# A change to a kernel

A Trainium2 kernel in raw Bass. Each change is traced through the code before it is run; then its result is given, and at the end why.

## The kernel

This version passes the check below. Parts that the changes do not touch are left out, as marked.

~~~python
import concourse.bass as bass
from concourse import mybir
from contextlib import ExitStack
import numpy as np
F32 = mybir.dt.float32
BF16 = mybir.dt.bfloat16
U32 = mybir.dt.uint32
ACT = mybir.ActivationFunctionType
ALU = mybir.AluOpType
AX = mybir.AxisListType.X
BATCH, SEQ, DIM = 32, 64, 256
TOKENS = BATCH * SEQ
P = 128
TILES = TOKENS // P
TG = 4
GROUPS = TILES // TG
GTOK = TG * P
# ... lines 18 to 22 left out
NGRP, TOPG, TOP0 = 4, 2, 4
E1, I1, TOP1 = 8, 1024, 2
# ... lines 25 to 46 left out
class Count:
    primed, base = False, 0
    def __init__(self, es, nc, name, per=1, step=1):
        self.sem, self.per, self.step = es.enter_context(nc.semaphore(name)), per, step
# ... lines 51 to 53 left out
class Banks:
# ... lines 55 to 63 left out
    def done(self, i):
        engine = self.uses[i][1]
# ... lines 66 to 76 left out
PAIRS = TILES // 2
PTOK = 2 * P
RG = 4
def pair_tiles(p):
    return slice(2 * p, 2 * p + 2)
def row_scores(nc, S, still, moving, pair_in_group):
    for t in range(2):
        for m in range(KC):
            for r in range(RG):
                rows = slice(32 * r, 32 * r + 32)
# ... lines 87 to 92 left out
def layer0(nc, es, io, fx):
    PJ, SB, OB = fx.PJ, fx.SB, fx.OB
    X, XTA = fx.X, fx.XT
    ROUNDS = PAIRS + 2
# ... lines 97 to 100 left out
    fill = {(i, s): [] for i in range(-1, ROUNDS) for s in range(4)}
# ... lines 102 to 142 left out
    def sem(name):
        return es.enter_context(nc.semaphore("l0_" + name))
# ... lines 145 to 147 left out
    ld_x, ld_xt, ld_c = (count(n, step=16) for n in ("ld_x", "ld_xt", "ld_c"))
# ... lines 149 to 156 left out
    with ExitStack() as mem:
        def sb(name, shape):
            return mem.enter_context(nc.sbuf_tensor("l0_" + name, shape, F32))
# ... lines 160 to 174 left out
        W, WX, WT = sb("W", [P, RG, 4 * P]), sb("WX", [P, RG, 4 * P]), sb("WT", [P, RG, 4, P])
        O, OT, O2, OT2 = sb("O", [P, 2, DIM]), sb("OT", [P, KC, PTOK]), sb("O2", [P, 2, DIM]), sb("OT2", [P, KC, PTOK])
        XT = sb("XT", [P, KC, PTOK])
# ... lines 178 to 182 left out
        with nc.Block() as block:
            @block.sync
            def _(sp):
# ... lines 186 to 189 left out
                def load(g):
                    if g:
                        pj.wait_full(sp, ("la_v", g - 1, 1))
                    sp.dma_start(XTIN[:], io["xT"][:, g * GTOK:(g + 1) * GTOK].rearrange(
                        "(m p) t -> p m t", p=P)).then_inc(ld_xt.sem, 16)
                    if g:
                        pj.wait_full(sp, ("xa_v", g - 1, 1))
                    sp.dma_start(CT[:], io["cT"][:, g * GTOK:(g + 1) * GTOK].rearrange(
                        "(m p) t -> p m t", p=P)).then_inc(ld_c.sem, 16)
                    sp.dma_start(X[:, g * TG:(g + 1) * TG, :], io["x"][g * GTOK:(g + 1) * GTOK, :].rearrange(
                        "(t p) d -> p t d", p=P)).then_inc(ld_x.sem, 16)
# ... lines 201 to 215 left out
            def _(pool):
# ... lines 217 to 219 left out
                for b in range(2):
                    for a in range(2):
                        half = slice(a * SEQ, (a + 1) * SEQ)
# ... lines 223 to 225 left out
                own = fx.pool_steps
# ... lines 227 to 268 left out
            def _(act):
# ... lines 270 to 303 left out
                def exps(j, which):
                    act.wait_ge(q_root.sem, q_root.at(j))
                    for r in which:
                        act.wait_ge(xs_used.sem, xs_used.at(j, r))
                        for t in range(2):
                            part = WX[:, r, t * PTOK:(t + 1) * PTOK]
# ... lines 310 to 351 left out
            def _(dve):
                own = fx.dve_steps
# ... lines 354 to 374 left out
                def inputs(i, s):
                    for use in fill[i, s]:
# ... lines 377 to 388 left out
                        elif name == "la_v":
                            both = slice(2 * n, 2 * n + 2)
                            for s in range(PER):
                                half = slice(s * SEQ, (s + 1) * SEQ)
# ... lines 393 to 403 left out
                        else:
                            for a in range(2):
                                half = slice(a * SEQ, (a + 1) * SEQ)
# ... lines 407 to 412 left out
                def outputs(p, full, done, to, extra):
                    for t in range(2):
# ... lines 415 to 422 left out
                        nc.vector.tensor_tensor(to(t), got[:, :, :, 0:16],
                                                sums.unsqueeze(3).broadcast_to([P, 8, 2, 16]),
                                                ALU.mult).then_inc(done.sem, 1)
# ... lines 426 to 437 left out
                def apply(p, n, rooted, done):
                    dve.wait_ge(rooted.sem, rooted.at(p))
                    for t in range(2):
                        x = X[:, 2 * p + t, :]
                        nc.vector.tensor_scalar(x, x, mv[:, n, t, 0:1], rs[:, n, t:t + 1], ALU.subtract,
                                                ALU.mult).then_inc(done.sem, 1)
# ... lines 444 to 453 left out
                for i in range(ROUNDS):
# ... lines 455 to 478 left out
                    if la(i):
                        if i % 2 == 0:
                            dve.wait_ge(ld_x.sem, ld_x.at(i // 2))
# ... lines 482 to 498 left out
            def _(pe):
# ... lines 500 to 587 left out
                for i in range(ROUNDS):
# ... lines 589 to 598 left out
                    if xa(i):
# ... lines 600 to 605 left out
                        row_scores(nc, SB, lambda rows, m, t, s: QX[rows, m, t * P + s * SEQ:t * P + (s + 1) * SEQ],
                                   lambda rows, m, seq: KX[rows, gx % 2, m, seq], j % 2).then_inc(xs_full.sem, 1)
# ... lines 608 to 686 left out
class Route:
    def __init__(self, es, nc, mem, kept, x, e, k, groups, slot_tiles, steps):
# ... lines 689 to 694 left out
        self.slot = sb("slot", [P, TILES, e])
# ... lines 696 to 703 left out
        self.past, self.own, self.low, self.lim = (sb(n, [P, e]) for n in ("past", "own", "low", "lim"))
        self.need, self.key, self.exp, self.rank, self.after = (sb(n, [P, 1]) for n in
                                                                ("need", "key", "exp", "rank", "after"))
# ... lines 707 to 709 left out
        self.tslot, self.texp, self.tneed = (self.table[:, i, :] for i in range(3))
# ... lines 711 to 714 left out
        self.placed = sem("placed")
# ... lines 716 to 719 left out
    def on_pe(self, nc, pe, before, ones, rank_bank, total_bank):
# ... lines 721 to 724 left out
        nc.tensor.matmul(total_bank[:, 0:n], ones[:], flat, start=True, stop=True).then_inc(self.counted, 1)
# ... lines 726 to 733 left out
    def on_dve(self, nc, dve, logits, tri, last_first, thresholds, rank_bank, total_bank, meanwhile=None):
# ... lines 735 to 789 left out
        count, slots = self.upto[:, TILES - 1, :], dst[:, pad:]
# ... lines 791 to 810 left out
        v.tensor_copy(self.pos[:], self.posf[:]).then_inc(self.placed, 1)
    def order_on_dve(self, nc, dve, slot_no, ident, tile_row, key_bank, table_bank, fill=None, fills=((), ())):
# ... lines 813 to 843 left out
        for i in fills[1]:
            fill(i)
        dve.wait_ge(self.counted, 3)
        v.tensor_copy(self.table[:].rearrange("p i n -> p (i n)"), table_bank[:, 0:3 * n]).then_inc(self.placed, 1)
    def order_on_pe(self, nc, pe, ones, key_bank, table_bank, between=None):
        pe.wait_ge(self.steps.sem, self.key_step)
        nc.tensor.matmul(key_bank[:, 0:P], ones[:], self.diag[:], start=True, stop=True).then_inc(self.counted, 1)
        if between:
            between()
# ... lines 853 to 859 stand in the diff
        do(dve, v.tensor_tensor(c, self.upto, each(self.low[:]), ALU.is_gt))
        do(dve, v.tensor_tensor(c, c, each(self.own[:]), ALU.mult))
        do(dve, v.tensor_reduce(self.req[:], c, AX, ALU.add))
# ... lines 863 to 884 stand in the diff
                step(i * 4 + b, b, None)
        if visit:
            visit()
        done = at
    for j in range(n - PEEL, n):
        step(j, j % 4, n - 1 - j)
# ... lines 891 to 904 stand in the diff
    own(pool, nc.gpsimd.tensor_tensor(x, x, rows[:, 0], ALU.add))
    own(pool, nc.gpsimd.tensor_tensor(x, x, rows[:, 1], ALU.add))
def moe0(nc, es, io, fx):
    NT = fx.NS0
# ... lines 909 to 914 stand in the diff
        def sem(name):
            return es.enter_context(nc.semaphore("m0_" + name))
        r = Route(es, nc, mem, (fx.pos0, fx.wt0), "r0_", E0, TOP0, NGRP, NT, fx.dve_steps)
        W13 = sb("W13", [P, KC, E0, IW])
        W2A, W2B = sb("W2A", [P, E0, DIM]), sb("W2B", [P, E0, DIM])
        S13, S2 = sb("S13", [P, KC, 2, SC * P]), sb("S2", [P, SC, DIM])
        GS, US, HS_T = sb("GS", [P, 2, GTOK]), sb("US", [P, 2, GTOK]), sb("HS", [P, 2, SC, GTOK])
        Z = sb("Z", [P, TILES, DIM])
        XG, XGT = sb("XG", [P, 4, DIM]), sb("XGT", [P, 2, KC * P])
        SG, H, HT = sb("SG", [P, 2, I0]), sb("H", [P, 2, I0]), sb("HT", [P, 2, 2, P])
        Y = sb("Y", [P, 2, DIM])
        BT, BH, BU, BY = fx.PJ, fx.SB[0:2], fx.SB[2:4], fx.OB
        ld_sh, ld_w, padded = sem("ld_sh"), sem("ld_w"), sem("padded")
        sh_full, sh_used, sh_h = sem("sh_full"), sem("sh_used"), sem("sh_h")
        z_full, z_used = sem("z_full"), sem("z_used")
        sent, in_place, z_added = [sem(f"sent{b}") for b in range(2)], sem("in_place"), sem("z_added")
        slots, rows_out = (x.rearrange("(s p) d -> p s d", p=P) for x in (fx.xs, fx.ys))
        ld_x = [sem(f"ld_x{b}") for b in range(4)]
        t_full, t_used = sem("t_full"), sem("t_used")
# ... lines 934 to 937 left out
        due, gathered = sem("due"), [sem(f"gathered{b}") for b in range(2)]
        with nc.Block() as block:
            @block.sync
            def _(sp):
# ... lines 942 to 950 left out
                    sp.dma_start(S2[lo:lo + n, c, :], io["w2"][at:at + n, E0 + e, :]).then_inc(ld_sh, 16)
                for m in range(KC):
                    sp.dma_start(W13[:, m], io["w13"][m, :, 0:E0, :]).then_inc(ld_w, 16)
                sp.dma_start(W2A[:], io["w2"][0:P, 0:E0, :]).then_inc(ld_w, 16)
# ... lines 955 to 973 stand in the diff
            @block.gpsimd
            def _(pool):
                nc.gpsimd.memset(S13[:, :, :, HS:], 0.0)
                nc.gpsimd.memset(S2[:, SC - 1, :], 0.0).then_inc(padded, 1)
                nc.gpsimd.memset(HT[:], 0.0)
                nc.gpsimd.memset(W2B[:], 0.0).then_inc(padded, 1)
                for n in range(POOL_GATES):
                    g, c = divmod(n, SC)
# ... lines 982 to 984 left out
                    nc.gpsimd.tensor_tensor(HS_T[:, g % 2, c, :], GS[:, n % 2, :], US[:, n % 2, :],
                                            ALU.mult).then_inc(sh_h, 1)
                pool.wait_ge(fx.slots_zeroed, 32)
                pool.wait_ge(r.placed, 1)
# ... lines 989 to 1019 stand in the diff
                act.wait_ge(padded, 2)
                for g in range(GROUPS):
                    for c in range(SC):
                        n = SC * g + c
# ... lines 1024 to 1029 left out
                    for p in range(2 * (g - 1), 2 * g) if g else ():
                        act.wait_ge(z_full, p + 1)
                        nc.scalar.activation(Z[:, pair_tiles(p), :], BY[p % 2][:].rearrange("p (t d) -> p t d", t=2),
                                             ACT.Copy).then_inc(z_used, 1)
                for p in range(PAIRS - 2, PAIRS):
                    act.wait_ge(z_full, p + 1)
                    nc.scalar.activation(Z[:, pair_tiles(p), :], BY[p % 2][:].rearrange("p (t d) -> p t d", t=2),
                                         ACT.Copy).then_inc(z_used, 1)
                def rows(j, b):
                    act.wait_ge(t_full, j + 5)
                    nc.scalar.activation(XGT[:, b % 2, :], BT[b % 2][:, 0:KC * P], ACT.Copy).then_inc(t_used, 1)
                def silu(j, b):
                    act.wait_ge(u_full, j + 1)
                    nc.scalar.activation(SG[:, b % 2, :], BU[b % 2][:, 0:I0], ACT.Silu).then_inc(gate, 1)
# ... lines 1044 to 1047 left out
                def store(j, b):
                    s = act.value_load(r.tslot[0:1, bass.ds(j, 1)], min_val=0, max_val=NT - 1)
                    act.wait_ge(y_used, j + 1)
                    act.dma_start(rows_out[:, bass.ds(s, 1), :], Y[:, b % 2, :].unsqueeze(1)).then_inc(stored[b % 2], 16)
                def step(j, b, ahead):
                    if follows(ahead, 3):
                        rows(j + 3, b + 3)
                    if follows(ahead, 2):
                        silu(j + 2, b + 2)
# ... lines 1057 to 1066 stand in the diff
            @block.vector
            def _(dve):
                def slot_numbers():
                    r.steps(dve, nc.vector.tensor_reduce(fx.slot_no[:, 1:2], fx.before[:], AX, ALU.add))
                    r.steps(dve, nc.vector.tensor_scalar(fx.slot_no[:, 0:1], fx.slot_no[:, 1:2], -1.0, float(P - 1),
# ... lines 1072 to 1075 left out
                dve.wait_ge(sh_h, POOL_GATES)
                def gated(n):
                    g, c = divmod(n, SC)
                    dve.wait_ge(sh_used, 2 * n + 2)
                    dve.wait_ge(z_full, 2 * (g - 1))
                    nc.vector.tensor_tensor(HS_T[:, g % 2, c, :], GS[:, n % 2, :], US[:, n % 2, :],
# ... lines 1082 to 1090 stand in the diff
                                            ALU.mult).then_inc(h_done, 1)
                def step(j, b, ahead):
                    if follows(ahead, 2):
                        product(j + 2, b + 2)
                    dve.wait_ge(y_full, j + 1)
                    dve.wait_ge(stored[b % 2], 8 * (j + (2 - b % 2)))
                    nc.vector.tensor_copy(Y[:, b % 2, :], BY[b % 2][:, 0:DIM]).then_inc(y_used, 1)
                product(0, 0)
                product(1, 1)
                tile_pipeline(dve, step, NT)
            @block.tensor
            def _(pe):
                pe.sem_inc(t_full, 4)
                pe.wait_ge(ld_sh, 8 * 16)
                def shared_up(g, parts=range(SC)):
                    for c in parts:
                        n = SC * g + c
                        for i in range(2):
                            if n:
                                pe.wait_ge(sh_used, 2 * n - 1 + i)
                            product(nc, BT[i][:], [S13[:, m, i, c * P:(c + 1) * P] for m in range(KC)],
                                    [fx.XT[:, m, g * GTOK:(g + 1) * GTOK] for m in range(KC)]).then_inc(sh_full, 1)
                def shared_down(g):
                    pe.wait_ge(sh_h, SC * (g + 1))
                    for i in range(2):
                        p = 2 * g + i
                        if p >= 2:
                            pe.wait_ge(z_used, p - 1)
                        for t in range(2):
                            tok = slice((2 * i + t) * P, (2 * i + t + 1) * P)
                            last = product(nc, BY[p % 2][:, t * DIM:(t + 1) * DIM],
                                           [HS_T[:, g % 2, c, tok] for c in range(SC)], [S2[:, c, :] for c in range(SC)])
                        last.then_inc(z_full, 1)
                shared_up(0)
                shared_up(1)
                shared_down(0)
                r.on_pe(nc, pe, fx.before, fx.ones, BH[0], BH[1])
# ... lines 1128 to 1137 stand in the diff
                    pe.wait_ge(ld_x[b], 4 * (j - b) + 16)
                    for m in range(KC):
                        last = nc.tensor.transpose(BT[b % 2][:, m * P:(m + 1) * P], XG[:, b, m * P:(m + 1) * P],
                                                   fx.ident[:])
                    last.then_inc(t_full, 1)
                def gate_up(j, b):
                    e = expert(j)
                    pe.wait_ge(t_used, j + 1)
                    for m in range(KC):
                        last = nc.tensor.matmul(BU[b % 2][:, 0:IW], XGT[:, b % 2, m * P:(m + 1) * P],
                                                W13[:, m, bass.ds(e, 1), :], start=m == 0, stop=m == KC - 1)
                    last.then_inc(u_full, 1)
                def turn_product(j, b):
                    pe.wait_ge(h_done, j + 1)
                    nc.tensor.transpose(BH[b % 2][:, 0:P], H[:, b % 2, 0:P], fx.ident[:])
                    nc.tensor.transpose(BH[b % 2][0:KI, P:2 * P], H[:, b % 2, P:I0], fx.ident[:]).then_inc(ht_full, 1)
                def step(j, b, ahead):
                    if follows(ahead, 3):
                        rows(j + 3, (b + 3) % 4)
                    if follows(ahead, 2):
                        gate_up(j + 2, b + 2)
                    if follows(ahead, 1):
                        turn_product(j + 1, b + 1)
                    e = expert(j)
                    if not follows(ahead, 2):
                        pe.wait_ge(y_used, j - 1)
                    pe.wait_ge(ht_used, j + 1)
                    nc.tensor.matmul(BY[b % 2][:, 0:DIM], HT[:, b % 2, 0, :], W2A[:, bass.ds(e, 1), :],
                                     start=True, stop=False)
                    nc.tensor.matmul(BY[b % 2][:, 0:DIM], HT[:, b % 2, 1, :], W2B[:, bass.ds(e, 1), :],
                                     start=False, stop=True).then_inc(y_full, 1)
                pe.wait_ge(r.placed, 3)
                pe.wait_ge(ld_w, 64)
                pe.wait_ge(sh_used, 2 * SC * GROUPS)
                pe.wait_ge(z_used, PAIRS)
# ... lines 1173 to 1179 left out
def layer1(nc, es, io, fx):
    PJ, SB, OB, X = fx.PJ, fx.SB, fx.OB, fx.X
    ROUNDS = range(-1, PAIRS + 2)
# ... lines 1183 to 1202 left out
    def sem(name):
        return es.enter_context(nc.semaphore("l1_" + name))
# ... lines 1205 to 1207 left out
    gathered, combined = [sem(f"gathered{b}") for b in range(2)], sem("combined")
# ... lines 1209 to 1216 left out
    q_squared, h_gelu = count("q_squared"), sem("h_gelu")
    NLOADS = 8 * 16
    with ExitStack() as mem:
        def sb(name, shape, dt=F32):
            return mem.enter_context(nc.sbuf_tensor("l1_" + name, shape, dt))
# ... lines 1222 to 1227 left out
        XT, XTX, XTR = (sb(n, [P, KC, PTOK]) for n in ("XT", "XTX", "XTR"))
# ... lines 1229 to 1231 left out
        WX = sb("WX", [P, 2, RG, KC, 4, SEQ])
# ... lines 1233 to 1237 left out
        SS, R = sb("SS", [P, 2, 2, H32]), sb("R", [P, 2, 2, H32])
        HR = sb("HR", [P, TOKENS])
        mx, den, den2 = sb("mx", [P, RG, 8]), sb("den", [P, 2, H16]), sb("den2", [P, 2, H32])
        st, mv, rs = sb("st", [P, 3, 2, 6]), sb("mv", [P, 3, 2, 2]), sb("rs", [P, 3, 2])
        with nc.Block() as block:
# ... lines 1243 to 1247 left out
                sp.dma_start(rw2[:], io["rw2"]).then_inc(ld_n, 16)
                for m in range(KC):
                    sp.dma_start(CT[:, m, :], io["cT"][m * P:(m + 1) * P, :]).then_inc(ld_c, 16)
            @block.gpsimd
# ... lines 1252 to 1258 stand in the diff
                    pool.sem_inc(combined, 1)
                def norm_root(n, p):
                    pool.wait_ge(ln_stats[n].sem, ln_stats[n].at(p))
                    own(pool, nc.gpsimd.tensor_scalar(rs[:, n], mv[:, n, :, 1], EPS_LN, None, ALU.add))
# ... lines 1263 to 1268 left out
                for a in range(2):
                    half = slice(a * SEQ, (a + 1) * SEQ)
# ... lines 1271 to 1301 left out
            def _(act):
# ... lines 1303 to 1318 left out
                for i in ROUNDS:
# ... lines 1320 to 1366 left out
                    if has(i + 1):
                        use = ("sa_v", i + 1)
                        pj.wait_full(act, use)
                        for a in range(2):
                            half = slice(a * SEQ, (a + 1) * SEQ)
# ... lines 1372 to 1379 left out
                    if i == PAIRS + 1:
                        pj.wait_emptied(act, ("r1_h", PAIRS - 2))
                        for lo in range(0, (PAIRS - 1) * PTOK, GTOK):
                            part = HR[:, lo:min(lo + GTOK, (PAIRS - 1) * PTOK)]
                            last = nc.scalar.activation(part, part, ACT.Gelu)
                        last.then_inc(h_gelu, 1)
# ... lines 1386 to 1401 left out
                    if has(i):
                        use = ("xb_v", i)
                        pj.wait_full(act, use)
                        for a in range(2):
                            half = slice(a * SEQ, (a + 1) * SEQ)
# ... lines 1407 to 1416 left out
            def _(dve):
                own = fx.dve_steps
# ... lines 1419 to 1422 left out
                nc.vector.tensor_copy(one_hot[:], fx.ident[:]).then_inc(masked, 1)
                nc.vector.tensor_copy(past[:], fx.cneg[:]).then_inc(masked, 1)
                def whole(p):
                    if 2 * p + 1 >= EARLY:
                        dve.wait_ge(combined, 2 * p + 2 - EARLY)
# ... lines 1428 to 1448 left out
                def outputs(p, full, done, to, sums, h, d):
                    for t in range(2):
# ... lines 1451 to 1454 left out
                        nc.vector.tensor_tensor(to[:, t], got[:, :, :, 0:d],
                                                total.unsqueeze(3).broadcast_to([P, h // 2, 2, d]),
                                                ALU.mult).then_inc(done.sem, 1)
                own_order = O[:].rearrange("p t (n s d) -> p t n s d", s=2, d=D16)
                cross_order = O2[:].rearrange("p t (s n d) -> p t n s d", s=2, d=D32)
                def head_sums(n, squares, done):
                    nc.vector.tensor_reduce(SS[:, n].rearrange("p t h -> p (t h)"),
                                            squares[:].rearrange("p t (h d) -> p (t h) d", d=D32), AX,
                                            ALU.add).then_inc(done.sem, 1)
# ... lines 1464 to 1517 left out
                for n, lo, hi in ((0, 0, TILES - 2), (1, TILES - 2, TILES)):
                    use = ("r1_logit", n)
                    pj.wait_full(dve, use)
                    nc.vector.tensor_copy(fx.LG1[:, lo:hi, :], pj.bank(use)[:, 0:(hi - lo) * E1].rearrange(
                        "p (t e) -> p t e", e=E1)).then_inc(pj.emptied["D"], 1)
            @block.tensor
            def _(pe):
# ... lines 1525 to 1545 left out
                def cross_scores(j, t):
                    for m in range(KC):
                        for s in range(PER):
                            tok = slice(t * P + s * SEQ, t * P + (s + 1) * SEQ)
                            for r in range(RG):
                                rows = slice(32 * r, 32 * r + 32)
# ... lines 1552 to 1554 left out
                for i in ROUNDS:
                    j = i - 1
                    if has(i):
# ... lines 1558 to 1563 left out
                        for t in range(2):
                            for m in range(KC):
                                at = (2 * t + m) * P
                                for s in range(PER):
                                    tok = slice(t * P + s * SEQ, t * P + (s + 1) * SEQ)
                                    for r in range(RG):
                                        rows = slice(32 * r, 32 * r + 32)
# ... lines 1571 to 1644 left out
                    if i == PAIRS + 1:
                        use = ("r1_logit", 0)
                        pj.before_fill(pe, use)
                        pe.wait_ge(h_gelu, 1)
# ... lines 1649 to 1682 left out
                    if has(i):
                        pe.wait_ge(ln_done[1].sem, ln_done[1].at(i, 1))
                        turn_pair(("xb_xtr", i), X[:, pair_tiles(i), :])
# ... lines 1686 to 1689 left out
                pj.wait_emptied(pe, ("r1_h", PAIRS - 1))
                for t in range(2):
                    last = nc.tensor.matmul(pj.bank(use)[:, t * E1:(t + 1) * E1],
                                            HR[:, (TILES - 2 + t) * P:(TILES - 1 + t) * P], rw2[:], start=True, stop=True)
                last.then_inc(pj.full, 1)
# ... lines 1695 to 1702 stand in the diff
        def sem(name):
            return es.enter_context(nc.semaphore("m1_" + name))
        X = fx.X
        r = Route(es, nc, mem, (fx.pos1, fx.wt1), "r1_", E1, TOP1, 0, NS, fx.dve_steps)
        AC, ZB, ACT_T = sb("AC", [P, TILES, E2]), sb("ZB", [P, DIM]), sb("ACT_T", [P, GROUPS, GTOK])
        ZP = sb("ZP", [P, E1, DIM])
        w1, w2 = sb("w1", [P, WB, KC, I1]), sb("w2", [P, E1, CH, DIM])
        b1 = sb("b1", [P, WB, CH])
        b1T, b2 = sb("b1T", [P, E1, CH]), sb("b2", [P, DIM])
        g1T, eye = sb("g1T", [P, E1, CH]), sb("eye", [P, E1, E2])
        XG, XGT = sb("XG", [P, 4, DIM]), sb("XGT", [P, 2, KC * P])
        HT, Y = sb("HT", [P, 2, CH, P]), sb("Y", [P, 2, DIM])
        GA = sb("GA", [P, TILES, TOP1, DIM])
        used, term = sb("used", [P, TOP1, E1]), sb("term", [P, TILES, E1])
        st, mv, rs = sb("st", [P, TILES, 6]), sb("mv", [P, TILES, 2]), sb("rs", [P, TILES])
        BT, BU, BH, BY = fx.PJ, fx.SB[0:2], fx.SB[2:4], fx.OB
        slots, rows_out = (x.rearrange("(s p) d -> p s d", p=P) for x in (fx.xs1, fx.ys1))
        ld_s, g_full = sem("ld_s"), sem("g_full")
        ld_w1 = [sem(f"ld_w1_{b}") for b in range(WB)]
        ld_w2 = [sem(f"ld_w2_{i}") for i in range(E1 // 2)]
        sent, in_place = [sem(f"sent{b}") for b in range(LAG)], sem("in_place")
        ld_x = [sem(f"ld_x{b}") for b in range(4)]
        used_full, side_full, side_used = sem("used_full"), sem("side_full"), sem("side_used")
        t_full, t_used = sem("t_full"), sem("t_used")
        u_full, h_gelu = sem("u_full"), sem("h_gelu")
        y_full, y_used, finished = sem("y_full"), sem("y_used"), sem("finished")
        stored = [sem(f"stored{b}") for b in range(2)]
        due, gathered = sem("due"), [sem(f"gathered{i}") for i in range(AHEAD)]
# ... lines 1731 to 1735 left out
        with nc.Block() as block:
            @block.sync
            def _(sp):
                for b in range(2):
                    sp.sem_inc(stored[b], 16)
                sp.wait_ge(fx.slots_zeroed1, 32)
                for dst, src in ((b1T, io["b1T"]), (eye, io["eye"])):
                    sp.dma_start(dst[:], src).then_inc(ld_s, 16)
                sp.dma_start(b2[0:E2, :], io["b2"]).then_inc(ld_s, 16)
                for e in range(E1):
# ... lines 1746 to 1770 stand in the diff
                    sp.wait_ge(stored[(b + 1) % 2], 8 * j + (16 if b % 2 == 0 else 24))
# ... lines 1772 to 1778 stand in the diff
                for p in range(POOL_WRITES, PAIRS):
                    sp.wait_ge(normed, p + 1)
                    sp.dma_start(io["out"][2 * p * P:2 * (p + 1) * P, :].rearrange("(t p) d -> p t d", p=P),
                                 X[:, pair_tiles(p)]).then_inc(written_late, 16)
                sp.wait_ge(written, 16 * POOL_WRITES)
                sp.wait_ge(written_late, 16 * (PAIRS - POOL_WRITES))
            @block.gpsimd
            def _(pool):
                own = fx.pool_steps
                pool.wait_ge(fx.slots_zeroed1, 32)
                pool.wait_ge(r.placed, 1)
                def landed(t):
                    pool.wait_ge(sent[t % LAG], 16 * TOP1 * (t // LAG + 1))
                    pool.sem_inc(in_place, 1)
                for t in range(TILES):
                    for k in range(TOP1):
                        pool.indirect_dma_start(
                            out=fx.xs1, out_offset=bass.IndirectOffsetOnAxis(ap=r.pos[:, t, k:k + 1], axis=0),
                            in_=X[:, t, :], in_offset=None).then_inc(sent[t % LAG], 16)
# ... lines 1798 to 1801 left out
                def gather(p):
                    if p >= AHEAD:
                        pool.wait_ge(gathered[p % AHEAD], 32 * TOP1 * (p // AHEAD))
                    for t in range(2 * p, 2 * p + 2):
                        pool.wait_ge(finished, pool.value_load(r.ready[0:1, t:t + 1], min_val=2, max_val=NS + 1))
                        pool.sem_inc(due, 1)
                        for k in range(TOP1):
                            pool.indirect_dma_start(
                                out=GA[:, t, k, :], out_offset=None, in_=fx.ys1,
                                in_offset=bass.IndirectOffsetOnAxis(ap=fx.pos1[:, t, k:k + 1], axis=0),
                            ).then_inc(gathered[p % AHEAD], 16)
# ... lines 1813 to 1817 left out
                def write(p):
                    pool.wait_ge(normed, p + 1)
                    pool.dma_start(io["out"][2 * p * P:2 * (p + 1) * P, :].rearrange("(t p) d -> p t d", p=P),
                                   X[:, pair_tiles(p)]).then_inc(written, 16)
                pool.wait_ge(r.placed, 3)
# ... lines 1823 to 1830 left out
            def _(act):
                r.on_act(nc, act)
                act.wait_ge(ld_s, 48)
                nc.scalar.activation(g1T[:], b1T[:], ACT.Gelu).then_inc(g_full, 1)
                def rows(j, b):
                    act.wait_ge(t_full, j + 5)
                    nc.scalar.activation(XGT[:, b % 2, :], BT[b % 2][:, 0:KC * P], ACT.Copy).then_inc(t_used, 1)
                def gelu(j, b):
                    for i in range(2):
                        act.wait_ge(u_full, 2 * j + i + 1)
                        for c in range(HC):
                            at = i * HC + c
                            last = nc.scalar.activation(HT[:, b % 2, at, :], BU[i][:, c * P:(c + 1) * P], ACT.Gelu,
                                                        bias=b1[:, b % WB, at:at + 1])
                        last.then_inc(h_gelu, 1)
                def step(j, b, ahead):
                    if follows(ahead, 2):
                        rows(j + 2, b)
                    if follows(ahead, 1):
                        gelu(j + 1, b + 1)
# ... lines 1851 to 1858 stand in the diff
            def _(dve):
                r.on_dve(nc, dve, fx.LG1[:], fx.tri[:], fx.last_first[:, 0:E1], fx.thresholds[:], BH[0], BH[1])
                r.order_on_dve(nc, dve, fx.slot_no[:], fx.ident[:], fx.tile_row[:], BT[0], BT[1])
                r.ready_on_dve(nc, dve, fx.ident[:], BU[0], BU[1], 1)
                do = r.steps
                dve.wait_ge(used_full, 1)
                do(dve, nc.vector.tensor_reduce(
                    used[:], BY[0][:, 0:TOP1 * TILES * E1].rearrange("p (k t e) -> p k e t", k=TOP1, t=TILES), AX,
# ... lines 1867 to 1884 left out
                for i in range(E1 // 2):
                    dve.wait_ge(ld_w2[i], 32)
# ... lines 1887 to 1901 left out
                dve.wait_ge(in_place, TILES)
                for p in range(PAIRS):
                    dve.wait_ge(side_full, GROUPS + p + 2)
                    nc.vector.tensor_tensor(X[:, pair_tiles(p)], side(("rest", p))[:].rearrange("p (t d) -> p t d", t=2),
                                            X[:, pair_tiles(p)], ALU.add).then_inc(side_used, 1)
# ... lines 1907 to 1913 left out
                for p in range(PAIRS):
                    dve.wait_ge(gathered[p % AHEAD], 32 * TOP1 * (p // AHEAD + 1))
# ... lines 1916 to 1931 left out
            def _(pe):
                pe.sem_inc(t_full, 4)
                pe.sem_inc(h_gelu, 2)
# ... lines 1935 to 1967 left out
                def rows(j, b):
                    pe.wait_ge(ld_x[b], 4 * (j - b) + 16)
                    for m in range(KC):
                        last = nc.tensor.transpose(BT[b % 2][:, m * P:(m + 1) * P],
                                                   XG[:, b, m * P:(m + 1) * P], fx.ident[:])
                    last.then_inc(t_full, 1)
                def up(j, b):
                    pe.wait_ge(t_used, j + 1)
                    pe.wait_ge(ld_w1[b], 8 * (j - b) + 32)
                    for i in range(2):
                        pe.wait_ge(h_gelu, 2 * j + i + 1)
# ... lines 1979 to 1985 left out
                def step(j, b, ahead):
                    if follows(ahead, 2):
                        rows(j + 2, (b + 2) % 4)
                    if follows(ahead, 1):
                        up(j + 1, (b + 1) % 4)
                    e = expert(j)
                    for i in range(2):
                        pe.wait_ge(h_gelu, 2 * j + i + 3)
                        for c in range(i * HC, (i + 1) * HC):
                            last = nc.tensor.matmul(BY[b % 2][:, 0:DIM], HT[:, b % 2, c, :],
                                                    w2[:, bass.ds(e, 1), c, :], start=c == 0, stop=c == CH - 1)
                    last.then_inc(y_full, 1)
                pe.wait_ge(r.placed, 2)
                rows(0, 0)
                rows(1, 1)
                pe.wait_ge(r.placed, 3)
                up(0, 0)
                pe.wait_ge(r.steps.sem, r.ac_step)
                tile_pipeline(pe, step, NS, ((8, sides(0, 2)), (12, sides(2, 4)), (16, sides(4, 6)), (20, sides(6, 8)),
                                             (24, sides(8, 10)), (28, sides(10, 13))))
class Fixed:
    pass
def decoder(nc, io):
    es = ExitStack()
    with es:
        fx = Fixed()
        def sb(name, shape):
            return es.enter_context(nc.sbuf_tensor(name, shape, F32))
        banks = [es.enter_context(nc.psum_tensor(f"bank{i}", [P, 512], F32)) for i in range(8)]
        fx.PJ, fx.SB, fx.OB = banks[0:2], banks[2:6], banks[6:8]
        fx.ident, fx.ones = sb("ident", [P, P]), sb("ones", [P, P])
        fx.cmask = sb("cmask", [P, SEQ])
        fx.cneg = sb("cneg", [P, SEQ])
        fx.hm16 = sb("hm16", [P, 8])
        fx.hm8 = sb("hm8", [P, 16])
        fx.neghalf, fx.epsln, fx.epsrms = sb("neghalf", [P, 1]), sb("epsln", [P, 1]), sb("epsrms", [P, 1])
        fx.NS0 = (TOKENS * TOP0 + E0 * (P - 1)) // P
        fx.NS1 = (TOKENS * TOP1 + E1 * (P - 1)) // P
        rows = fx.NS0 * P
        fx.xs, fx.ys = (nc.dram_tensor(n, (rows, DIM), F32).ap() for n in ("xs", "ys"))
        fx.xs1, fx.ys1 = (nc.dram_tensor(n, (rows, DIM), F32).ap() for n, rows in
                          (("xs1", fx.NS1 * P), ("ys1", fx.NS1 * P)))
        fx.tri = sb("tri", [P, NGRP, NGRP])
        fx.last_first = sb("last_first", [P, E0])
        fx.before = sb("before", [P, P])
        fx.thresholds = sb("thresholds", [P, TILES])
        fx.tile_row = sb("tile_row", list(io["tile_row"].shape))
        fx.slot_no = sb("slot_no", [P, 2])
        fx.zeros = sb("zeros", [P, DIM])
        fx.dve_steps, fx.pool_steps = (Steps(es.enter_context(nc.semaphore(n))) for n in ("dve_steps", "pool_steps"))
        fx.slots_zeroed = es.enter_context(nc.semaphore("slots_zeroed"))
        fx.slots_zeroed1 = es.enter_context(nc.semaphore("slots_zeroed1"))
        fx.LG, fx.LG1 = sb("LG", [P, TILES, E0]), sb("LG1", [P, TILES, E1])
        (fx.pos0, fx.wt0), (fx.pos1, fx.wt1) = (
            (es.enter_context(nc.sbuf_tensor(n + "pos", [P, TILES, k], U32)), sb(n + "wt", [P, TILES, k]))
            for n, k in (("r0_", TOP0), ("r1_", TOP1)))
        fx.ready = es.enter_context(nc.semaphore("constants"))
        fx.READY = 15 * 16
# ... lines 2044 to 2052 left out
        fx.X, fx.GA = sb("X", [P, TILES, DIM]), sb("GA", [P, 2, TOP0, DIM])
        with ExitStack() as turned:
            fx.XT = turned.enter_context(nc.sbuf_tensor("XT", [P, KC, TOKENS], F32))
# ... lines 2056 to 2059 left out
def layouts(a):
# ... lines 2061 to 2102 left out
    ar["b1"] = np.tile(a["L1_ffn_b1"][None], (P, 1, 1))
# ... lines 2104 to 2113 left out
    io = {}
    for name, v in arrays.items():
        io[name] = nc.dram_tensor("in_" + name, v.shape, mybir.dt.from_np(v.dtype), kind="ExternalInput").ap()
# ... lines 2117 to 2120 left out
~~~

## The check

Each version is built for the chip and then run in the instruction-level simulator with its race detector on. The run must end, and the outputs must be finite and agree with the reference within bounds. A version can fail by a data race, a semaphore race, a deadlock, NaN or inf, wrong values, a read of memory that it has not written, or a refusal by the build. The simulator fills memory that was never written with NaN and refuses most reads of bytes that still belong to an earlier tile. The race detector takes semaphore waits and drains, with what follows from them, as order. Queue order serves between TensorE's matmuls and transposes, except in the row-tile case below; on another engine it does not order a compute instruction's write after an earlier compute instruction's read, whatever the distance. It also counts as data races, when nothing orders them, two engines on one PSUM bank and 32-partition quadrant, reads included; two matmuls from different row tiles of one tiling mode into one bank and quadrant; and two Pool instructions in which different Q7 cores both read or both write the same 16 partitions, the cores being counted from each operand's start partition. A wait on an engine's compute instruction covers its earlier compute instructions. Most reads of SBUF or PSUM bytes last written under another tensor's name are refused, padding included.

## Change 1, to the kernel above

~~~diff
--- before.py
+++ after.py
@@ -853,7 +853,7 @@
         pe.wait_ge(self.steps.sem, self.table_step)
         nc.tensor.matmul(table_bank[:, 0:3 * self.slot_tiles], ones[:], self.vals[:].rearrange("p i n -> p (i n)"),
                          start=True, stop=True).then_inc(self.counted, 1)
-    def ready_on_dve(self, nc, dve, ident, req_bank, ready_bank, ahead):
+    def ready_on_dve(self, nc, dve, ident, req_bank, ready_bank, ahead, fill=None, fills=((), ())):
         do, e, v = self.steps, self.e, nc.vector
         each = lambda ap: ap.unsqueeze(1).broadcast_to([P, TILES, e])
         c = self.cmp[:, 0:TILES * e].rearrange("p (t e) -> p t e", e=e)
@@ -863,22 +863,27 @@
         do(dve, v.tensor_scalar(self.after[:], self.rank[:], 1.0 + ahead, None, ALU.add))
         do(dve, v.tensor_scalar(self.req[:], self.req[:], self.after[:, 0:1], None, ALU.mult))
         self.req_step = do.k
+        for i in fills[0]:
+            fill(i)
         dve.wait_ge(self.counted, 4)
         do(dve, v.tensor_reduce(self.last[0:TILES, :], req_bank[0:TILES, 0:P], AX, ALU.max))
         do(dve, v.tensor_scalar(self.diag[0:TILES, 0:TILES], ident[0:TILES, 0:TILES], self.last[0:TILES, 0:1], None,
                                 ALU.mult))
         self.ready_step = do.k
+        for i in fills[1]:
+            fill(i)
         dve.wait_ge(self.counted, 5)
         v.tensor_copy(self.ready[:], ready_bank[:, 0:TILES]).then_inc(self.placed, 1)
-    def ready_on_pe(self, nc, pe, ones, ident, req_bank, ready_bank):
+    def ready_on_pe(self, nc, pe, ones, ident, req_bank, ready_bank, between=None):
         pe.wait_ge(self.steps.sem, self.req_step)
         nc.tensor.transpose(req_bank[0:TILES, 0:P], self.req[:], ident[:]).then_inc(self.counted, 1)
+        if between:
+            between()
         pe.wait_ge(self.steps.sem, self.ready_step)
         nc.tensor.matmul(ready_bank[:, 0:TILES], ones[0:TILES, :], self.diag[0:TILES, 0:TILES],
                          start=True, stop=True).then_inc(self.counted, 1)
 PEEL = 7
-def tile_pipeline(engine, step, n, visits=()):
-    done = 0
+def tile_pipeline(engine, step, n, visits=(), done=0):
     for at, visit in (*visits, (n - PEEL, None)):
         with engine.Fori(done // 4, at // 4) as i:
             for b in range(4):
@@ -891,14 +896,18 @@
 def follows(ahead, k):
     return ahead is None or ahead >= k
 EARLY = 12
-def fetch_rows(nc, pool, fx, t, done):
+def fetch_row(pool, fx, t, k, done):
+    pool.indirect_dma_start(
+        out=fx.GA[:, t % 2, k, :], out_offset=None, in_=fx.ys,
+        in_offset=bass.IndirectOffsetOnAxis(ap=fx.pos0[:, t, k:k + 1], axis=0)).then_inc(done, 16)
+def fetch_rows(pool, fx, t, done):
     for k in range(TOP0):
-        pool.indirect_dma_start(
-            out=fx.GA[:, t % 2, k, :], out_offset=None, in_=fx.ys,
-            in_offset=bass.IndirectOffsetOnAxis(ap=fx.pos0[:, t, k:k + 1], axis=0)).then_inc(done, 16)
-def add_rows(nc, pool, fx, t, own):
+        fetch_row(pool, fx, t, k, done)
+def add_rows(nc, pool, fx, t, own, fetch=None):
     rows, x = fx.GA[:, t % 2], fx.X[:, t, :]
     for k in range(TOP0):
+        if fetch:
+            fetch(k)
         last = nc.gpsimd.tensor_scalar(rows[:, k], rows[:, k], fx.wt0[:, t, k:k + 1], 1.0, ALU.mult, ALU.mult)
     own(pool, last)
     own(pool, nc.gpsimd.tensor_tensor(rows[:, 0:2], rows[:, 0:2], rows[:, 2:4], ALU.add))
@@ -909,6 +918,7 @@
     IW, KI = 2 * I0, I0 - P
     HS, SC = SHARED * I0, 3
     POOL_GATES = 2 * SC + 1
+    FIRST, CHECKED = 7, 32
     with ExitStack() as mem:
         def sb(name, shape, dt=F32):
             return mem.enter_context(nc.sbuf_tensor("m0_" + name, shape, dt))
@@ -955,19 +965,24 @@
                 sp.wait_ge(padded, 2)
                 sp.dma_start(W2B[0:KI], io["w2"][P:I0, 0:E0, :]).then_inc(ld_w, 16)
                 sp.wait_ge(r.placed, 2)
-                def slot(j):
-                    return sp.value_load(r.tslot[0:1, bass.ds(j, 1)], min_val=0, max_val=NT - 1)
-                def load(j, b):
-                    need, s = sp.value_load(r.tneed[0:1, bass.ds(j, 1)], min_val=1, max_val=TILES), slot(j)
+                def load(j, b, checked=None):
+                    if checked is not None:
+                        need = sp.value_load(r.tneed[0:1, bass.ds(checked, 1)], min_val=1, max_val=TILES)
+                    s = sp.value_load(r.tslot[0:1, bass.ds(j, 1)], min_val=0, max_val=NT - 1)
                     sp.wait_ge(t_full, j + 1)
-                    sp.wait_ge(in_place, need)
+                    if checked is not None:
+                        sp.wait_ge(in_place, need)
                     sp.dma_start(XG[:, b, :].unsqueeze(1), slots[:, bass.ds(s, 1), :]).then_inc(ld_x[b], 16)
-                for j in range(7):
+                load(FIRST, FIRST % 4, FIRST)
+                with sp.Fori(0, CHECKED // 4) as i:
+                    for b in range(4):
+                        load(i * 4 + (FIRST + 1 + b), b, i * 4 + (FIRST + 4) if b == 0 else None)
+                sp.wait_ge(in_place, TILES)
+                with sp.Fori(0, (NT - FIRST - 1 - CHECKED) // 4) as i:
+                    for b in range(4):
+                        load(i * 4 + (FIRST + 1 + CHECKED + b), b)
+                for j in range(NT - (NT - FIRST - 1) % 4, NT):
                     load(j, j % 4)
-                def step(j, b, ahead):
-                    if follows(ahead, 7):
-                        load(j + 7, (b + 3) % 4)
-                tile_pipeline(sp, step, NT)
                 for b in range(2):
                     sp.wait_ge(stored[b], 16 + 16 * ((NT + 1 - b) // 2))
                 sp.sem_inc(y_used, 2)
@@ -989,31 +1004,38 @@
                 def landed(t):
                     pool.wait_ge(sent[t % 2], 16 * TOP0 * (t // 2 + 1))
                     pool.sem_inc(in_place, 1)
+                def add_shared(t, half):
+                    part = fx.X[:, t, half * P:(half + 1) * P]
+                    pool.wait_ge(z_used, t // 2 + 1)
+                    nc.gpsimd.tensor_tensor(part, part, Z[:, t, half * P:(half + 1) * P], ALU.add).then_inc(z_added, 1)
                 for t in range(TILES):
                     for k in range(TOP0):
                         pool.indirect_dma_start(
                             out=fx.xs, out_offset=bass.IndirectOffsetOnAxis(ap=r.pos[:, t, k:k + 1], axis=0),
                             in_=fx.X[:, t, :], in_offset=None).then_inc(sent[t % 2], 16)
-                    if t:
-                        landed(t - 1)
+                        if t and k == 1:
+                            landed(t - 1)
+                        if t and k % 2:
+                            add_shared(t - 1, k // 2)
                 landed(TILES - 1)
-                pool.wait_ge(z_used, PAIRS)
-                for p in range(PAIRS):
-                    nc.gpsimd.tensor_tensor(fx.X[:, pair_tiles(p), :], fx.X[:, pair_tiles(p), :], Z[:, pair_tiles(p), :],
-                                            ALU.add).then_inc(z_added, 1)
-                pool.wait_ge(z_added, PAIRS)
+                for half in range(2):
+                    add_shared(TILES - 1, half)
+                pool.wait_ge(z_added, 2 * TILES)
                 own = fx.pool_steps
-                def gather(t):
+                def may_fetch(t):
                     pool.wait_ge(y_used, pool.value_load(r.ready[0:1, t:t + 1], min_val=3, max_val=NT + 2))
                     pool.sem_inc(due, 1)
-                    fetch_rows(nc, pool, fx, t, gathered[t % 2])
+                def fetch(t, k):
+                    fetch_row(pool, fx, t, k, gathered[t % 2])
                 pool.wait_ge(r.placed, 3)
-                gather(0)
+                may_fetch(0)
+                for k in range(TOP0):
+                    fetch(0, k)
                 for t in range(EARLY):
                     if t + 1 < EARLY:
-                        gather(t + 1)
+                        may_fetch(t + 1)
                     pool.wait_ge(gathered[t % 2], 16 * TOP0 * (t // 2 + 1))
-                    add_rows(nc, pool, fx, t, own)
+                    add_rows(nc, pool, fx, t, own, (lambda k: fetch(t + 1, k)) if t + 1 < EARLY else None)
             @block.scalar
             def _(act):
                 r.on_act(nc, act)
@@ -1057,10 +1079,22 @@
                     if follows(ahead, 1):
                         turned_product(j + 1, b + 1)
                     store(j, b)
+                def load(j, b):
+                    need = act.value_load(r.tneed[0:1, j:j + 1], min_val=1, max_val=TILES)
+                    s = act.value_load(r.tslot[0:1, j:j + 1], min_val=0, max_val=NT - 1)
+                    act.wait_ge(t_full, j + 1)
+                    act.wait_ge(in_place, need)
+                    act.dma_start(XG[:, b, :].unsqueeze(1), slots[:, bass.ds(s, 1), :]).then_inc(ld_x[b], 16)
+                act.wait_ge(r.placed, 2)
+                for j in range(4):
+                    load(j, j)
                 rows(0, 0)
+                load(4, 0)
                 rows(1, 1)
+                load(5, 1)
                 silu(0, 0)
                 rows(2, 2)
+                load(6, 2)
                 silu(1, 1)
                 turned_product(0, 0)
                 tile_pipeline(act, step, NT)
@@ -1082,9 +1116,8 @@
                                             ALU.mult).then_inc(sh_h, 1)
                 r.order_on_dve(nc, dve, fx.slot_no[:], fx.ident[:], fx.tile_row[:], BU[0], BU[1], gated,
                                ((POOL_GATES, POOL_GATES + 1), (POOL_GATES + 2,)))
-                for n in range(POOL_GATES + 3, SC * GROUPS):
-                    gated(n)
-                r.ready_on_dve(nc, dve, fx.ident[:], BU[0], BU[1], 2)
+                r.ready_on_dve(nc, dve, fx.ident[:], BU[0], BU[1], 2, gated,
+                               ((POOL_GATES + 3,), (POOL_GATES + 4,)))
                 def product(j, b):
                     dve.wait_ge(gate, j + 1)
                     nc.vector.tensor_tensor(H[:, b % 2, :], BU[b % 2][:, I0:IW], SG[:, b % 2, :],
@@ -1128,10 +1161,10 @@
                 shared_up(2)
                 shared_down(1)
                 r.order_on_pe(nc, pe, fx.ones, BU[0], BU[1], lambda: shared_up(3, (0,)))
-                shared_up(3, (1, 2))
+                shared_up(3, (1,))
+                r.ready_on_pe(nc, pe, fx.ones, fx.ident, BU[0], BU[1], lambda: shared_up(3, (2,)))
                 shared_down(2)
                 shared_down(3)
-                r.ready_on_pe(nc, pe, fx.ones, fx.ident, BU[0], BU[1])
                 def expert(j):
                     return pe.value_load(r.texp[0:1, bass.ds(j, 1)], min_val=0, max_val=E0 - 1)
                 def rows(j, b):
@@ -1252,7 +1285,7 @@
             def _(pool):
                 own = fx.pool_steps
                 def fetch(t):
-                    fetch_rows(nc, pool, fx, t, gathered[t % 2])
+                    fetch_rows(pool, fx, t, gathered[t % 2])
                 def combine(t):
                     pool.wait_ge(gathered[t % 2], 16 * TOP0 * ((t - EARLY) // 2 + 1))
                     add_rows(nc, pool, fx, t, own)
@@ -1695,8 +1728,8 @@
 def moe1(nc, es, io, fx):
     NS, CH = fx.NS1, I1 // P
     E2 = 2 * E1
-    HC, WB = CH // 2, 4
-    AHEAD, LAG, POOL_WRITES = 2, 4, PAIRS - 2
+    HC, WB, CHECKED = CH // 2, 4, 12
+    AHEAD, LAG, POOL_WRITES = 2, 1, PAIRS - 2
     with ExitStack() as mem:
         def sb(name, shape):
             return mem.enter_context(nc.sbuf_tensor("m1_" + name, shape, F32))
@@ -1746,25 +1779,25 @@
                     sp.dma_start(w2[:, e], io["m1_w2"][:, e]).then_inc(ld_w2[e // 2], 16)
                 def slot(j):
                     return sp.value_load(r.tslot[0:1, bass.ds(j, 1)], min_val=0, max_val=NS - 1)
-                def load(j, b):
-                    need, s = sp.value_load(r.tneed[0:1, bass.ds(j, 1)], min_val=1, max_val=TILES), slot(j)
+                def load(j, b, checked):
+                    if checked:
+                        need = sp.value_load(r.tneed[0:1, bass.ds(j, 1)], min_val=1, max_val=TILES)
+                    s = slot(j)
                     sp.wait_ge(t_full, j + 1)
-                    sp.wait_ge(in_place, need)
+                    if checked:
+                        sp.wait_ge(in_place, need)
                     sp.dma_start(XG[:, b, :].unsqueeze(1), slots[:, bass.ds(s, 1), :]).then_inc(ld_x[b], 16)
-                def load_w1(j, b, freed=None):
+                def load_w1(j, b, freed):
                     e = sp.value_load(r.texp[0:1, bass.ds(j, 1)], min_val=0, max_val=E1 - 1)
-                    if freed is not None:
-                        sp.wait_ge(h_gelu, freed)
+                    sp.wait_ge(h_gelu, freed)
                     sp.dma_start(w1[:, b].unsqueeze(2), io["m1_w1"][:, :, bass.ds(e, 1), :]).then_inc(ld_w1[b], 16)
                     sp.dma_start(b1[:, b].unsqueeze(1), io["b1T"][:, bass.ds(e, 1), :]).then_inc(ld_w1[b], 16)
                 sp.wait_ge(r.placed, 2)
-                for j in range(WB):
-                    load_w1(j, j)
-                    for i in ((0, 1), (2, 3), (), (4, 5))[j]:
-                        load(i, i % 4)
-                def step(j, b, ahead):
+                for j in (4, 5):
+                    load(j, j % 4, True)
+                def step(j, b, ahead, checked=False):
                     if follows(ahead, 6):
-                        load(j + 6, (b + 2) % 4)
+                        load(j + 6, (b + 2) % 4, checked)
                     if follows(ahead, WB):
                         load_w1(j + WB, b, 2 * j + 4)
                     s = slot(j)
@@ -1772,7 +1805,11 @@
                     sp.sem_inc(finished, 1)
                     sp.wait_ge(y_used, j + 1)
                     sp.dma_start(rows_out[:, bass.ds(s, 1), :], Y[:, b % 2, :].unsqueeze(1)).then_inc(stored[b % 2], 16)
-                tile_pipeline(sp, step, NS)
+                with sp.Fori(0, CHECKED // 4) as i:
+                    for b in range(4):
+                        step(i * 4 + b, b, None, True)
+                sp.wait_ge(in_place, TILES)
+                tile_pipeline(sp, step, NS, done=CHECKED)
                 for b in range(2):
                     sp.wait_ge(stored[b], 16 + 16 * ((NS + 1 - b) // 2))
                 sp.sem_inc(finished, 1)
@@ -1851,8 +1888,23 @@
                     act.wait_ge(y_full, j + 1)
                     act.wait_ge(stored[b % 2], 8 * (j + (2 - b % 2)))
                     nc.scalar.activation(Y[:, b % 2, :], BY[b % 2][:, 0:DIM], ACT.Copy).then_inc(y_used, 1)
-                rows(0, 0)
-                rows(1, 1)
+                def load(j):
+                    need = act.value_load(r.tneed[0:1, j:j + 1], min_val=1, max_val=TILES)
+                    s = act.value_load(r.tslot[0:1, j:j + 1], min_val=0, max_val=NS - 1)
+                    act.wait_ge(in_place, need)
+                    act.dma_start(XG[:, j, :].unsqueeze(1), slots[:, bass.ds(s, 1), :]).then_inc(ld_x[j], 16)
+                def load_w1(j):
+                    e = act.value_load(r.texp[0:1, j:j + 1], min_val=0, max_val=E1 - 1)
+                    act.dma_start(w1[:, j].unsqueeze(2), io["m1_w1"][:, :, bass.ds(e, 1), :]).then_inc(ld_w1[j], 16)
+                    act.dma_start(b1[:, j].unsqueeze(1), io["b1T"][:, bass.ds(e, 1), :]).then_inc(ld_w1[j], 16)
+                act.wait_ge(r.placed, 2)
+                for j in range(2):
+                    load_w1(j)
+                for j in range(4):
+                    load(j)
+                for j in range(2):
+                    rows(j, j)
+                    load_w1(2 + j)
                 gelu(0, 0)
                 tile_pipeline(act, step, NS)
             @block.vector
~~~

### Trace

1. Hunks in order.
 - `ready_on_dve`/`ready_on_pe` gain `fill`/`between`. They touch `counted` 4 and 5, and banks BU[0], BU[1].
 - `tile_pipeline` gains `done`.
 - `fetch_row` is split out, and `add_rows` gains `fetch` (GA, `gathered`).
 - moe0 SP: loads 7 up, with fewer `in_place` checks.
 - moe0 Pool: shared addition inside the scatter loop (X, Z, `z_used`, `z_added`), and fetches spread between the scalings.
 - moe0 ACT: loads 0 to 6 (XG, `ld_x`).
 - moe0 DVE and PE: gates 10 and 11 and `shared_up(3, (2,))` move inside the ready phase.
 - layer1: call signature.
 - moe1: LAG 4 to 1, SP loads 4 up, ACT loads 0 to 3 and w1 0 to 3, and a `done=CHECKED` pipeline.

2. Ready phase: can it form a cycle? PE runs `shared_up(3, (1,))` (n=10), then waits `req_step`. DVE reaches `req_step` before any new fill. `gated(10)` waits `sh_used` 22, from n=10, already issued on PE, and `z_full` 2*(3-1)=4, from `shared_down(1)`, earlier on PE. After the transpose PE runs n=11, whose waits are `sh_used` 21 and 22. DVE then waits `counted` 4, sets `ready_step`, and `gated(11)` waits `sh_used` 24 from n=11. PE then waits `ready_step`, which precedes `gated(11)`. No cycle. ACT must reach n=10 and n=11. At g=2 it evacuates pairs 2 and 3, needing `z_full` 4, which is met. At g=3 its pairs 4 and 5 come after all three c, so `shared_down(2)` after ready is late enough. `shared_down(2)` needs `z_used` 3 and 4 (pairs 2 and 3), and `shared_down(3)` needs 5 and 6, which ACT gives once pairs 4 and 5 are full.

3. Banks in that phase. The req transpose overwrites BU[0], which DVE read as the key bank, and the ready matmul overwrites BU[1], the table bank. DVE's table copy precedes `req_step`, and a wait on a DVE instruction covers earlier ones. `shared_up` writes BT only. HS_T[1, 1] and [1, 2] were read by `shared_down(1)`, which `z_full` 4 closes. `sh_h` reaches 12 in DVE order.

4. Pool scatter in moe0. Tile t issues k=0 and 1 on `sent[t%2]`, then `landed(t-1)` waits `sent[(t-1)%2]` >= 64*((t-1)//2+1). Could tile t feed that count? It uses the other semaphore, and tile t+1 is issued only after this wait. For t=1, `sent[0]`>=64 with only tile 0 on it. For t=15, tile 14 waits 512 = 8 tiles*64. The count is sound.
 `add_shared(t-1, 0)` at k=1 follows `landed(t-1)`, so the scatter's read of X tile t-1 is complete before the in-place write. k=3 gives half 1. Halves are 128 columns of 256, disjoint. Z of tile t-1 belongs to pair (t-1)//2, evacuated at `z_used` (t-1)//2+1, which is the wait used. Increments: 15*2+2=32 = 2*TILES. All operands are SBUF, start at partition 0, and each core keeps its own partitions.

5. Does Pool waiting on `z_used` deadlock with ACT waiting on `in_place`? ACT issues all eight Z evacuations before `load(0, 0)`. PE reaches `shared_down(3)` without any `ld_x` wait. So `z_used` reaches 8 without `in_place`, and the scatter finishes.

6. ACT loads in moe0. `act.wait_ge(r.placed, 2)` precedes the reads of tneed and tslot. Loads 0 to 3 need `t_full` 1 to 4, and PE primes 4. `load(4, 0)` needs 5, the same value as `rows(0, 0)`. Load 5 needs 6 and load 6 needs 7, each just waited by `rows(1, 1)` and `rows(2, 2)`. No new PE event is required. PE's opening calls (1173-1179) are left out, but ACT's sequence of waits on PE is unchanged.
 SP's load 7 needs `t_full` 8, which is `rows(3)`, in PE step 0 as `rows(j + 3)`. That one waits `ld_x[3]`>=16, from ACT's load 3. So both data and semaphore pass from ACT to SP in order. Load 8 on `ld_x[0]` needs `t_full` 9, after `rows(4)` waited 32. No two in-flight loads share a semaphore.

7. SP coverage of slots. Loads 7, then 8+4i+b for i 0..7, giving 8..39; b matches j mod 4. Next is 40+4i+b, and the tail is the last (NT-8)%4. E0 is not printed; NT-8-32 and NT-8 have the same remainder mod 4, so loop and tail meet exactly. Checks: need[7], then need[11] before 8, 9, 10 and 11, up to need[39], then TILES. Is need[8..10] <= need[11]? This holds if the table is sorted by need. The names `key` and `rank`, and `ready` built as a maximum rank over slots, point to an order by need, but the key's formula is in left-out lines. If it held a different major term, loads would race scatters. The printed lines do not show such a term.

8. Fetch interleave. `may_fetch(t+1)` waits `y_used`, then tile t's data is awaited, and each `fetch(t + 1, k)` writes GA[(t+1)%2] while the scaling uses GA[t%2]. The last user of the former is `add_rows(t-1)`, whose final operation goes through `own`. The former code relied on the same point for its fetch. `gathered[(t+1)%2]` was drained at tile t-1. The lambda runs within its own iteration, so t is right, and for t=11 it is None. The `own` body is left out; the adds chained in `add_rows` need it to wait.

9. moe1 LAG=1: `sent` has one semaphore. Does the landing wait fall behind the issue? Lines 1798-1801 are left out. In the passing code with four semaphores and the landing after the issue, landing tile t-4 after issuing tile t would put both on `sent[t%4]`, a shared count. The distance must then be at most LAG-1=3. If written through LAG it becomes 0: tile t issues 2 DMAs, waits 32*(t+1), increments. That is sound. A hard-coded distance would be unsound; nothing printed shows one.

10. moe1 ACT and SP. `placed` 2 precedes the value loads. ACT's loads 0 to 3 omit `t_full`, whose value would be at most the primed 4. Each w1 buffer gets two DMAs, 32 in total, and `up(0)` waits `ld_w1[0]`>=32. w1 2 and 3 are issued after `rows(0, 0)` and `rows(1, 1)`, which need only PE's rows 0 and 1; PE issues both before `up`. SP load 4 needs `t_full` 5 and load 5 needs 6, both from those rows. SP's step 0 `load_w1(4, 0, 4)` waits for gelu(0), which follows `up(0)`, so `ld_w1[0]` is already 32. The bias b1 reaches ACT through `u_full`.

11. moe1 counts. NS=(4096+1016)//128=39. Steps 0..11 check loads 6..17 each, then `in_place` 16 is awaited, then `Fori(3, 8)` covers 12..31, and the peel covers 32..38. Load 38 comes at ahead=6. Pool's scatter waits for nothing from SP past `placed`, so the TILES wait ends.

12. Forecast. No certain fault appears. The riskiest new accesses are SP's loads 8 to 10 of xs under need[11], closed by the checked wait at b == 0 if the table is sorted, and moe1's single `sent` semaphore, closed if the landing distance follows LAG. Both rest on left-out lines. The expected result is a pass; the residual risk is a data or semaphore race.

Verdict before the run: it passes the check (chance of passing: 83 in 100).

### Result

The version failed with a data race.

~~~text
RaceCondition: Single-core race (core 0)
READ(m1_w2) without proper synchronization with prior op WRITE(m1_w2) that updates m1_ld_w2_1 to 16, but this READ only waited on m1_ld_w2_1 >= 0. The prior op is SDMA packets on HWDGE queue of SP (qSPDynamicHW) engines 0,1,2,3,4,5,6,7,8,9,10,11,12,13,14,15 (#132 on engine 0).
Prior Instruction I-10036 :  SP DMACopy out=[dt.float32@m1_w2_set+4096:[[16384, 128], [1, 2048]]] in=[dt.float32@in_m1_w2_set+4096:[[16384, 128], [1, 2048]]] queue=qSPDynamicHW mode=Copy oob_is_err=True cce_op=AluOpType.bypass single_packet=False ant_dge_precooked=True  update:S[m1_ld_w2_1]+=16
Current Instruction I-12361 :  PE Matmult out=[dt.float32@bank6_set:[[512, 128], [1, 256]]] in=[dt.float32@m1_w2_set:R[PE_tmp_12359][[16384, 128], [1, 256]], dt.float32@m1_HT_set:[[2048, 128], [1, 128]]] start_tensor_calc=True stop_tensor_calc=False tile_size=(128, 128) tile_position=(0, 0) 
~~~

## Trying a fix

The PE matmul in moe1's `step` reads `w2` of a register-held expert. Offset 4096 over 2048 elements per expert is expert 2, whose load is the first of two on `ld_w2[1]`, hence 16. PE holds only >= 0 there: its printed lines wait on `ld_w1`, never on `ld_w2`. Before the change SP issued `load_w1(0, 0)` after all `w2` loads on its own queue. A completion increment follows the earlier writes on its engines, so `up`'s wait on `ld_w1` most likely covered `w2` too. The change moved w1 0 to 3 to `act.dma_start`, which nothing orders after SP's loads. Steps 9 to 11 hold but miss this. PE needs 32 on each of the four semaphores before its first expert product; one set of waits before `tile_pipeline` serves every expert. In moe0, `pe.wait_ge(ld_w, 64)` already covers the weights.

~~~diff
--- before.py
+++ after.py
@@ -2053,4 +2053,6 @@
                 pe.wait_ge(r.placed, 3)
                 up(0, 0)
+                for i in range(E1 // 2):
+                    pe.wait_ge(ld_w2[i], 32)
                 pe.wait_ge(r.steps.sem, r.ac_step)
                 tile_pipeline(pe, step, NS, ((8, sides(0, 2)), (12, sides(2, 4)), (16, sides(4, 6)), (20, sides(6, 8)),
~~~

Each `ld_w2[i]` receives two increments of 16, so 32 means both experts' weights have landed, and the waits precede every product in `step`. SP issues these loads before it waits on anything from PE's pipeline, and DVE already waits for the same 32, so no cycle forms. What remains is a second fault behind this one: another read that leaned on SP's queue, or the order of the slot table. A pass is likely. Chance of passing: 83 in 100.

The patched version passed the check.

The run confirms that waiting for 32 on all four `ld_w2` semaphores ends the reported race, and that no second fault stops this check; the patched version was not run on a chip. The patch cures the fault and keeps the whole change. Slot 0's product, which reads one expert, now waits for the loads of all eight, since one set of waits has to serve an expert number held in a register. The printed lines show no other place to mend.

## Why change 1 failed

The Trainium skill's DMA page supplies the deciding rule: each engine's increment lands only after that engine's earlier writes, and these 128-partition loads use all 16 engines. Before the change, PE's waits on `ld_w1` and on `ld_x` both rested on SP loads issued after the `w2` loads. A chip could be harmed: ACT's increments say nothing of SP loads still queued, so stale weights may be multiplied (not run).

The trace in hindsight. Step 10 is where the fault was missed. It traced the moved loads' own buffers, as in "`up(0)` waits `ld_w1[0]`>=32", and never asked what else those waits had been covering. No step followed `w2` from SP to PE.

The printed code shows the gap. The `w2` loads stand just before the removed SP calls `load_w1(j, j)`. The printed wait `dve.wait_ge(ld_w2[i], 32)` is on DVE, after `ready_on_dve`, and nothing printed makes PE's slot 0 wait for it.

Step 12's "No certain fault appears" fell with this. Its two named risks, the need order of loads 8 to 10 and `LAG` of 1, stand unchanged in the patched version, so the check does not object to them.

To carry over. When DMA loads move from one issuing queue to another, list every earlier load on the old queue and check that each consumer still waits for it, directly, through a later load on that queue using the same engines, or through another engine that has waited for it.
